# A change to a kernel

A Trainium2 kernel in Tile. Each change is traced through the code before it is run; then its result is given, and at the end why.

## The inputs

From the reference program:

~~~python
kernel_name = 'mk_prb_d1_jaxref_r4_55c6e7'
~~~

The reference program's inputs, by name, type and shape:

~~~text
L0_attn_hidden_states: float32 [4, 2048, 256]
L0_attn_Wq: float32 [256, 256]
L0_attn_Wk: float32 [256, 256]
L0_attn_Wv: float32 [256, 256]
L0_attn_conv_q: float32 [256, 4]
L0_attn_conv_k: float32 [256, 4]
L0_attn_conv_v: float32 [256, 4]
L0_attn_W_init: float32 [1, 16, 16, 16]
L0_attn_ln_gamma: float32 [16]
L0_attn_ln_beta: float32 [16]
L0_attn_Wg: float32 [256, 256]
L0_attn_Wo: float32 [256, 256]
L0_ffn_Wr: float32 [256, 16]
L0_ffn_br: float32 [16]
L0_ffn_W1: float32 [16, 256, 256]
L0_ffn_b1: float32 [16, 256]
L0_ffn_g1: float32 [16, 256]
L0_ffn_be1: float32 [16, 256]
L0_ffn_W2: float32 [16, 256, 256]
L0_ffn_b2: float32 [16, 256]
~~~

## The kernel

This version passes the check below. Parts that the changes do not touch are left out, as marked.

~~~python
from contextlib import ExitStack
import concourse.bass as bass
import concourse.tile as tile
from concourse import mybir
from concourse.masks import make_identity
from concourse._compat import with_exitstack
FP = mybir.dt.float32
I32 = mybir.dt.int32
AF = mybir.ActivationFunctionType
ALU = mybir.AluOpType
AX = mybir.AxisListType
PSUM = bass.MemoryType.PSUM
DRAM = bass.MemoryType.DRAM
PE = mybir.EngineType.PE
DVE = mybir.EngineType.DVE
P = 128
LN_EPS = 1e-5
L2_EPS = 1e-12
@with_exitstack
def titans_moe_kernel(
    ctx: ExitStack,
    tc: tile.TileContext,
# ... lines 23 to 25 left out
):
    nc = tc.nc
    B, L, D = x.shape
    N = B * L
    H = W_init.shape[1]
    DK = W_init.shape[2]
    E = Wr.shape[1]
    KS = conv_q.shape[1]
    HALO = KS - 1
    BLK = 512
    NB = N // BLK
    BPB = L // BLK
    NC = BLK // P
    NTT = N // P
    HH = H // 2
    NS = (2 * N + E * (P - 1)) // P
    xf = x.rearrange("b l d -> (b l) d")
    of = out.rearrange("b l d -> (b l) d")
    SPLIT = 12
    LANES = 3
    const = ctx.enter_context(tc.tile_pool(name="const", bufs=1))
    keep = ctx.enter_context(tc.tile_pool(name="keep", bufs=1))
    stp = ctx.enter_context(tc.tile_pool(name="stp", bufs=2))
    dram = ctx.enter_context(tc.tile_pool(name="dram", bufs=1, space=DRAM))
    pmm = ctx.enter_context(tc.tile_pool(name="pmm", bufs=6, space=PSUM))
    po = ctx.enter_context(tc.tile_pool(name="po", bufs=1, space=PSUM))
    pst = ctx.enter_context(tc.tile_pool(name="pst", bufs=1, space=PSUM))
    def bank():
        return pmm.tile([P, BLK], FP, name="mm")
    RW = D + 2
    xn_d = dram.tile([N, D], FP, name="xn_d")
    NQ = -(-NS // LANES)
    xs_d = dram.tile([P * NQ * LANES, RW], FP, name="xs_d")
    y_d = dram.tile([2 * N + LANES * P, D], FP, name="y_d")
    XB = 2 * BLK
    LATE = (NB - SPLIT) * XB
    SCR = NB * XB
    WSZ = E * 2 * D
    BIG = max(LATE + 2 * WSZ + E * D, SCR + 10 * XB)
    big = keep.tile([P, BIG], FP, name="big")
    SCRN = BIG - SCR
    assert SPLIT % BPB == 0
    scr = big[:, SCR:]
    TAIL = SCRN - 4 * BLK
# ... lines 70 to 75 left out
    def at(off, n):
        return big[:, off : off + n]
    def block_at(i):
        return (i - SPLIT) * XB if i >= SPLIT else LATE + i * XB
# ... lines 80 to 82 left out
    b1b = at(LATE + 2 * WSZ, E * D).rearrange("p (e k) -> p e k", e=E)
    def load_w(w, src, j, n, eng):
        es = slice(j * n, (j + 1) * n)
        eng.dma_start(
            out=w[:, es, :].rearrange("p e (a o) -> p e a o", a=2),
            in_=src[es].rearrange("e (a p) o -> p e a o", p=P),
        )
    def load_b1(j):
        es = bass.ts(j, E // 2)
        nc.sync.dma_start(
            out=b1b[:, es, :].rearrange("p e o -> p (e o)"),
            in_=b1[es].rearrange("e o -> (e o)").partition_broadcast(P),
        )
    ident = const.tile([P, P], FP, name="ident")
    make_identity(nc, ident)
    nhalf = const.tile([P, NC], FP, name="nhalf")
    nc.gpsimd.memset(nhalf, -0.5)
    row_i = const.tile([P, NTT, 2, 2], I32, name="row_i")
    nc.gpsimd.iota(
        row_i[:, :, :, 0], pattern=[[2 * P, NTT], [1, 2]], base=0, channel_multiplier=2
    )
    pos_i = const.tile([P, 2, NTT], I32, name="pos_i")
    et_i = const.tile([1, NS], I32, name="et_i")
    g1T = const.tile([P, E, 4], FP, name="g1T")
    wr = const.tile([P, 2, E], FP, name="wr")
    brb = const.tile([P, E], FP, name="brb")
    wT = {}
    def load_weight(n, w, eng):
        j = len(wT)
        wl = scr[:, TAIL - (j + 1) * 2 * D : TAIL - j * 2 * D].rearrange(
            "p (o i) -> p o i", o=2
        )
        wT[n] = const.tile([P, 2, D], FP, name=f"w{n}T")
        eng.dma_start(out=wl, in_=w.rearrange("(o p) i -> p o i", p=P))
        return wl
    def turn_weight(n, wl):
        pw = bank()
        for a in range(2):
            for o in range(2):
                nc.tensor.transpose(
                    pw[:, a * D + o * P : a * D + (o + 1) * P],
                    wl[:, o, bass.ts(a, P)], ident,
                )
        nc.scalar.copy(wT[n].rearrange("p a o -> p (a o)"), pw)
    cw = {n: const.tile([P, 2, KS], FP, name=f"c{n}") for n in "kqv"}
    bd = const.tile([P, P], FP, name="bd")
    nc.gpsimd.memset(bd, 1.0)
    bd3 = bd.rearrange("p (h d) -> p h d", d=DK)
    nc.gpsimd.affine_select(
        out=bd3, in_=bd3, pattern=[[-DK, HH], [0, DK]], compare_op=ALU.is_ge,
        fill=0.0, base=0, channel_multiplier=1,
    )
    nc.gpsimd.affine_select(
        out=bd3, in_=bd3, pattern=[[DK, HH], [0, DK]], compare_op=ALU.is_ge,
        fill=0.0, base=DK - 1, channel_multiplier=-1,
    )
    cz = const.tile([P, P], FP, name="cz")
    nc.gpsimd.memset(cz, 1.0)
    nc.gpsimd.affine_select(
        out=cz, in_=cz, pattern=[[1, P]], compare_op=ALU.is_ge,
        fill=0.0, base=0, channel_multiplier=-1,
    )
    ex = const.tile([P, NC, 2, P], FP, name="ex")
    exf = ex.rearrange("p c o q -> p (c o q)")
    nc.gpsimd.memset(exf, 1.0)
    ex3 = exf.rearrange("p (c h d) -> p c h d", c=NC, d=DK)
    nc.gpsimd.affine_select(
        out=ex3, in_=ex3, pattern=[[-32, NC], [-1, H], [0, DK]],
        compare_op=ALU.is_equal, fill=0.0, base=0, channel_multiplier=1,
    )
    tiny = const.tile([P, 1], FP, name="tiny")
    nc.gpsimd.memset(tiny, LN_EPS * L2_EPS)
    tiny2 = const.tile([P, 1], FP, name="tiny2")
    nc.gpsimd.memset(tiny2, L2_EPS)
    s0c = const.tile([P, 2, DK], FP, name="s0c")
    s0 = const.tile([P, 2, P], FP, name="s0")
    gb = const.tile([P, 2], FP, name="gb")
    def load_small():
        for n, w in (("k", conv_k), ("v", conv_v), ("q", conv_q)):
            nc.scalar.dma_start(out=cw[n], in_=w.rearrange("(a p) j -> p a j", p=P))
        nc.scalar.dma_start(
            out=s0c, in_=W_init[0].rearrange("(o h) k v -> (h k) o v", o=2)
        )
    def load_norm():
        for j, w in enumerate((ln_gamma, ln_beta)):
            for h in range(HH):
                nc.sync.dma_start(
                    out=gb[bass.ts(h, DK), j : j + 1],
                    in_=w.rearrange("(d o) -> d o", o=1),
                )
    hm = const.tile([P, HH], FP, name="hm")
    par = const.tile([P, 2], FP, name="par")
    cen = const.tile([P, P], FP, name="cen")
    hv = const.tile([P, 2, 2, 32], FP, name="hv")
    nc.gpsimd.memset(hv, 0.0)
    NVZ = 2
    vzs = [const.tile([P, 2 * H * 32], FP, name=f"vz{r}") for r in range(NVZ)]
    for t in vzs:
        nc.gpsimd.memset(t, 0.0)
    halo = {n: const.tile([P, 2, HALO], FP, name=f"halo_{n}") for n in "kqv"}
    none = const.tile([P, 4], FP, name="none")
    nc.gpsimd.memset(none, 0.0)
    czb = cz.unsqueeze(1).to_broadcast([P, 4, P])
    bdb = (
        bd.rearrange("p (r v) -> p r v", r=4).unsqueeze(1).to_broadcast([P, 2, 4, 32])
    )
    def more_constants():
        for n in "kqv":
            nc.vector.tensor_scalar(
                cw[n][:, :, KS - 1], cw[n][:, :, KS - 1], 1.0, None, ALU.add
            )
        nc.vector.tensor_copy(hm, bd3[:, :, 0])
        nc.vector.tensor_reduce(par, hm.rearrange("p (r j) -> p j r", j=2), AX.X, ALU.add)
        nc.vector.scalar_tensor_tensor(cen, bd, -1.0 / DK, ident, ALU.mult, ALU.add)
        for o in range(2):
            for z, f in enumerate((1.0 / DK, LN_EPS)):
                nc.vector.tensor_scalar(
                    hv[:, z, o, bass.ts(o, HH)], hm, f, None, ALU.mult
                )
        s0m = const.tile([P, 2], FP, name="s0m")
        nc.vector.tensor_reduce(s0m, s0c, AX.X, ALU.add)
        nc.vector.scalar_tensor_tensor(
            s0c, s0m.unsqueeze(2).to_broadcast([P, 2, DK]), -1.0 / DK, s0c,
            ALU.mult, ALU.add,
        )
        for o in range(2):
            nc.vector.tensor_tensor(
                s0[:, o, :].rearrange("p (h d) -> p h d", d=DK), bd3,
                s0c[:, o, :].unsqueeze(1).to_broadcast([P, HH, DK]), ALU.mult,
            )
    TE = NTT * E
    logit = scr[:, 0:TE].rearrange("p (t e) -> p t e", e=E)
    XT = NC * D
    assert TE + 3 * XT + 10 * D <= TAIL
    def x_at(i):
        return at(block_at(i), XB).rearrange("p (c d) -> p c d", c=NC)
    def xn_at(i):
        o_ = TE + i % 3 * XT
        return scr[:, o_ : o_ + XT].rearrange("p (c d) -> p c d", c=NC)
    def ln_load(i):
        for cs in ((0, 2), (2, 4)) if i == 0 else ((0, 4),):
            nc.sync.dma_start(
                out=x_at(i)[:, cs[0] : cs[1], :],
                in_=xf[i * BLK + cs[0] * P : i * BLK + cs[1] * P, :].rearrange(
                    "(c p) d -> p c d", p=P
                ),
            )
    def ln_norm(i, sp):
        xt, xn = x_at(i), xn_at(i)
        st = sp.tile([P, NC, 6], FP, name="st")
        mv = sp.tile([P, NC, 2], FP, name="mv")
        for c in range(NC):
            nc.vector.bn_stats(st[:, c, :], xt[:, c, :])
            nc.vector.bn_aggr(mv[:, c, :], st[:, c, :])
        ve = sp.tile([P, NC], FP, name="ve")
        nc.vector.tensor_scalar(ve, mv[:, :, 1], LN_EPS, None, ALU.add)
        rs = sp.tile([P, NC], FP, name="rs")
        nc.gpsimd.tensor_tensor(rs, ve, nhalf, ALU.pow)
        mr = sp.tile([P, NC], FP, name="mr")
        nc.vector.scalar_tensor_tensor(mr, mv[:, :, 0], -1.0, rs, ALU.mult, ALU.mult)
        for c in range(NC):
            if c % 2 == 0:
                nc.scalar.activation(
                    xn[:, c, :], xt[:, c, :], AF.Identity,
                    bias=mr[:, c : c + 1], scale=rs[:, c : c + 1],
                )
            else:
                nc.gpsimd.tensor_scalar(
                    xn[:, c, :], xt[:, c, :], rs[:, c : c + 1], mr[:, c : c + 1],
                    ALU.mult, ALU.add,
                )
        nc.sync.dma_start(
            out=xn_d[bass.ts(i, BLK), :].rearrange("(c p) d -> p c d", p=P), in_=xn
        )
    def ln_turn(i):
        xn = xn_at(i)
        for a in range(2):
            pt = bank()
            for c in range(NC):
                nc.tensor.transpose(
                    pt[:, bass.ts(c, P)], xn[:, c, bass.ts(a, P)], ident
                )
            nc.scalar.copy(xnT[i][:, a, :], pt)
    def ln_logits(i):
        pt = bank()
        for c in range(NC):
            for a in range(2):
                nc.tensor.matmul(
                    pt[:, bass.ts(c, E)], xnT[i][:, a, bass.ts(c, P)], wr[:, a, :],
                    start=(a == 0), stop=(a == 1),
                )
        nc.vector.tensor_tensor(
            logit[:, bass.ts(i, NC), :],
            pt[:, 0 : NC * E].rearrange("p (c e) -> p c e", e=E),
            brb.unsqueeze(1).to_broadcast([P, NC, E]), ALU.add,
        )
    def ln(n, sp):
        if n < NB:
            ln_norm(n, sp)
        if 0 <= n - 2 < NB:
            ln_logits(n - 2)
        if 0 <= n - 1 < NB:
            ln_turn(n - 1)
    def routing(qp):
        room = {"at": TE, "end": 7 * TE}
        def take(n):
            o_ = room["at"]
            room["at"] += n
            assert room["at"] <= room["end"]
            return scr[:, o_ : o_ + n]
        def big_():
            return take(TE).rearrange("p (t e) -> p t e", e=E)
        t, l2, sa, tot = big_(), big_(), big_(), big_()
        oh = [big_(), big_()]
        room["end"] = TAIL
        def small():
            return take(NTT)
        def over_e(t):
            return t.unsqueeze(2).to_broadcast([P, NTT, E])
        iom = take(E)
        nc.gpsimd.iota(
            iom, pattern=[[1, E]], base=-E, channel_multiplier=0,
            allow_small_or_imprecise_dtypes=True,
        )
        iomb = iom.unsqueeze(1).to_broadcast([P, NTT, E])
        ones = take(P)
        nc.gpsimd.memset(ones, 1.0)
        tri = take(P)
        nc.gpsimd.affine_select(
            out=tri, in_=ones, pattern=[[1, P]], compare_op=ALU.is_gt,
            fill=0.0, base=0, channel_multiplier=-1,
        )
        io64 = take(NTT)
        nc.gpsimd.iota(
            io64, pattern=[[P, NTT]], base=0, channel_multiplier=0,
            allow_small_or_imprecise_dtypes=True,
        )
        ios = take(NS)[0:1, :]
        nc.gpsimd.iota(
            ios, pattern=[[1, NS]], base=0, channel_multiplier=0,
            allow_small_or_imprecise_dtypes=True,
        )
        def first_max(src, k):
            m = small()
            nc.vector.tensor_reduce(m, src, AX.X, ALU.max)
            yield
            nc.vector.tensor_tensor(t, src, over_e(m), ALU.is_equal)
            yield
            nc.vector.tensor_tensor(t, t, iomb, ALU.mult)
            yield
            ix = small()
            nc.vector.tensor_reduce(ix, t, AX.X, ALU.min)
            yield
            nc.vector.tensor_tensor(oh[k], iomb, over_e(ix), ALU.is_equal)
            yield
            return m
        m1 = yield from first_max(logit, 0)
        nc.vector.scalar_tensor_tensor(l2, oh[0], -3.0e38, logit, ALU.mult, ALU.add)
        yield
        m2 = yield from first_max(l2, 1)
        msk = l2
        nc.vector.tensor_tensor(msk, oh[0], oh[1], ALU.add)
        hb = NTT // 2
        for j in range(2):
            pt = bank()
            nc.tensor.matmul(
                pt, ones, msk[:, bass.ts(j, hb), :], start=True, stop=True
            )
            nc.scalar.copy(
                tot[:, bass.ts(j, hb), :], pt.rearrange("p (t e) -> p t e", e=E)
            )
        yield
        def scan(src, n, mk):
            cur, s, r = src, 1, 0
            while s < n:
                nxt = mk(r)
                nc.vector.tensor_copy(nxt[:, 0:s], cur[:, 0:s])
                nc.vector.tensor_tensor(
                    nxt[:, s:n], cur[:, s:n], cur[:, 0 : n - s], ALU.add
                )
                yield
                cur, s, r = nxt, 2 * s, r + 1
            return cur
        inc = yield from scan(tot, NTT, lambda r: (sa, t)[r % 2])
        cnt = take(E)
        nc.vector.tensor_copy(cnt, inc[:, NTT - 1, :])
        pos = sa
        nc.vector.tensor_tensor(pos, inc, tot, ALU.subtract)
        yield
        for j in range(2):
            pt = bank()
            nc.tensor.matmul(pt, tri, msk[:, bass.ts(j, hb), :], start=True, stop=True)
            nc.vector.tensor_tensor(
                pos[:, bass.ts(j, hb), :], pos[:, bass.ts(j, hb), :],
                pt.rearrange("p (t e) -> p t e", e=E), ALU.add,
            )
        yield
        cmpt = tot.rearrange("p t e -> p (t e)").rearrange("p (e t) -> p e t", e=E)
        nc.vector.tensor_tensor(
            cmpt, cnt.unsqueeze(2).to_broadcast([P, E, NTT]),
            io64.unsqueeze(1).to_broadcast([P, E, NTT]), ALU.is_gt,
        )
        yield
        nt = take(E)
        nc.vector.tensor_reduce(nt, cmpt, AX.X, ALU.add)
        yield
        tend = yield from scan(nt, E, lambda r: take(E))
        base = take(E)
        nc.vector.tensor_tensor(base, tend, nt, ALU.subtract)
        nc.vector.tensor_scalar(base, base, float(P), None, ALU.mult)
        nc.vector.tensor_tensor(
            pos, pos, base.unsqueeze(1).to_broadcast([P, NTT, E]), ALU.add
        )
        yield
        posf = take(2 * NTT).rearrange("p (k t) -> p k t", k=2)
        for k in range(2):
            nc.vector.tensor_tensor(t, pos, oh[k], ALU.mult)
            yield
            nc.vector.tensor_reduce(posf[:, k, :], t, AX.X, ALU.add)
            yield
        nc.vector.tensor_copy(pos_i, posf)
        yield
        room["at"], room["end"] = 2 * TE, 5 * TE
        nc.vector.tensor_tensor(t, logit, over_e(m1), ALU.subtract)
        nc.scalar.activation(t, t, AF.Exp)
        e2 = small()
        nc.vector.tensor_tensor(e2, m2, m1, ALU.subtract)
        nc.scalar.activation(e2, e2, AF.Exp)
        yield
        sm = small()
        nc.vector.tensor_reduce(sm, t, AX.X, ALU.add)
        yield
        p1 = small()
        nc.vector.reciprocal(p1, sm)
        p2 = small()
        nc.vector.tensor_tensor(p2, e2, p1, ALU.mult)
        den = small()
        nc.vector.tensor_tensor(den, p1, p2, ALU.add)
        nc.vector.tensor_scalar(den, den, 1e-9, None, ALU.max)
        rden = small()
        nc.vector.reciprocal(rden, den)
        for k, p in enumerate((p1, p2)):
            nc.vector.tensor_tensor(row_i[:, :, k, 1].bitcast(FP), p, rden, ALU.mult)
        yield
        le = take(NS * E)[0:1, :].rearrange("p (s e) -> p s e", e=E)
        nc.vector.tensor_tensor(
            le, ios.unsqueeze(2).to_broadcast([1, NS, E]),
            tend[0:1, :].unsqueeze(1).to_broadcast([1, NS, E]), ALU.is_ge,
        )
        yield
        et = take(NS)[0:1, :]
        nc.vector.tensor_reduce(et, le, AX.X, ALU.add)
        nc.vector.tensor_scalar(et_i, et, float(E - 1), None, ALU.min)
        yield
    def name(ins):
        return ins.ins if isinstance(ins, bass.BassInstruction) else ins
    def wait_for(ins, others):
        for o in others:
            tc.add_manual_dep(
                name(ins), o.name,
                mybir.DependencyInfo(
                    mybir.DependencyClass.Sync, mybir.DependencyReason.DATA
                ),
                reason="rows of several scatters",
            )
    def scatter_rows(done, dst, index, src):
        ins = nc.gpsimd.indirect_dma_start(
            out=dst[:, :],
            out_offset=bass.IndirectOffsetOnAxis(ap=index, axis=0),
            in_=src,
            in_offset=None,
        )
        tc.keep_in_program_order(ins)
# ... lines 456 to 463 left out
    NXT = 7
# ... lines 465 to 467 left out
    ]
    assert NXT * 2 * RW <= WSZ // 2 and LANES * RW <= XB
    empty = at(LATE, LANES * RW).rearrange("p (q w) -> p q w", q=LANES)
    def load_rows(g):
        t = xt2[g % NXT]
        nc.sync.dma_start(
            out=t[:, :, 0:D],
            in_=xn_d[bass.ts(g, P), :].unsqueeze(1).to_broadcast([P, 2, D]),
        )
    def scatter():
        for g in range(NTT):
            t = xt2[g % NXT]
            tc.keep_in_program_order(
                nc.gpsimd.tensor_copy(
                    t[:, :, D : D + 2].bitcast(I32), row_i[:, g]
                )
            )
            for k in range(2):
                scatter_rows(xs_done, xs_d, pos_i[:, k, g : g + 1], t[:, k, :])
                if k == 1 and g + NXT < NTT:
                    load_rows(g + NXT)
                yield
    def empty_row():
        nc.gpsimd.memset(empty, 0.0)
        nc.gpsimd.iota(
            empty[:, :, D : D + 1].bitcast(I32), pattern=[[P, LANES], [1, 1]],
            base=2 * N, channel_multiplier=1,
        )
    A = {}
    G = {}
    state = {}
    todo = {"ln": 2, "route": None, "scatter": None}
    def tick():
        if todo["scatter"] is not None:
            if next(todo["scatter"], "end") == "end":
                todo["scatter"] = None
    def tick_behind(ins):
        if todo["scatter"] is not None:
            n = len(xs_done)
            tick()
            if len(xs_done) > n:
                wait_for(xs_done[-1], [name(ins)])
    def over_d(t, n):
        return t.unsqueeze(2).to_broadcast([P, n, DK])
    def values(t):
        return t.rearrange("p (a s d) -> p a s d", s=4, d=DK)[:, :, 0:4:3, :]
    def project(i, n, bp):
        a_ = A.setdefault(i, {})
        def work():
            return (
                bp.tile([P, HALO + BLK], FP, name="raw"),
                bp.tile([P, BLK], FP, name="acc"),
            )
        room = work()
        zT = bp.tile([P, 2, BLK], FP, name=f"{n}T", bufs=1 if n == "v" else 2)
        a_[n] = zT
        for o in range(2):
            raw, acc = room if o == 0 else work()
            pp = bank()
            for a in range(2):
                nc.tensor.matmul(
                    pp, wT[n][:, a, bass.ts(o, P)], xnT[i][:, a, :],
                    start=(a == 0), stop=(a == 1),
                )
            nc.scalar.copy(
                raw[:, 0:HALO], halo[n][:, o, :] if i % BPB > 0 else none[:, 0:HALO]
            )
            nc.scalar.copy(raw[:, HALO:], pp)
            if i % BPB < BPB - 1:
                nc.scalar.copy(halo[n][:, o, :], pp[:, BLK - HALO :])
            nc.scalar.activation(
                acc, pp, AF.Copy, scale=cw[n][:, o, KS - 1 : KS]
            )
            for j in range(KS - 1):
                nc.vector.scalar_tensor_tensor(
                    acc, raw[:, j : j + BLK], cw[n][:, o, j : j + 1], acc,
                    ALU.mult, ALU.add,
                )
            nc.scalar.activation(zT[:, o, :], acc, AF.Silu)
            tick()
    def keys(i, bp):
        a_ = A[i]
        kt = bp.tile([P, NC, D], FP, name="kt")
        ss = bp.tile([P, NC, H], FP, name="ss", bufs=1)
        for u in range(2):
            pt = bank()
            for c in range(2):
                for o in range(2):
                    nc.tensor.transpose(
                        pt[:, c * D + o * P : c * D + (o + 1) * P],
                        a_["k"][:, o, bass.ts(2 * u + c, P)], ident,
                    )
            nc.scalar.copy(kt[:, 2 * u : 2 * u + 2, :].rearrange("p c d -> p (c d)"), pt)
            sq = bp.tile([P, BLK], FP, name="sqk", bufs=1)
            nc.scalar.activation(sq, pt, AF.Square)
            nc.vector.tensor_reduce(
                ss[:, 2 * u : 2 * u + 2, :].rearrange("p c h -> p (c h)"),
                sq.rearrange("p (h d) -> p h d", d=DK), AX.X, ALU.add,
            )
        a_["kt"], a_["ss"] = kt, ss
    def keys_root(i, bp):
        ss = A[i]["ss"]
        nc.scalar.activation(ss, ss, AF.Sqrt, bias=tiny2)
    def keys_rest(i, bp):
        rn = bp.tile([P, NC, H], FP, name="rn")
        nc.vector.reciprocal(rn, A[i]["ss"])
        A[i]["rn"] = rn
    def vals(i, u):
        a_ = A[i]
        a_.setdefault("vz", [])
        pt = bank()
        for c in range(2):
            for o in range(2):
                nc.tensor.matmul(
                    pt[:, c * D + o * P : c * D + (o + 1) * P],
                    a_["v"][:, o, bass.ts(2 * u + c, P)], cen,
                    start=True, stop=True,
                )
        vz = vzs[(2 * i + u) % NVZ]
        rn = a_["rn"][:, 2 * u : 2 * u + 2, :].rearrange("p c h -> p (c h)")
        nc.vector.tensor_tensor(
            values(vz),
            pt.rearrange("p (a s d) -> p a s d", s=2, d=DK),
            over_d(rn, 2 * H).rearrange("p (a s) d -> p a s d", s=2),
            ALU.mult,
        )
        for c in range(2):
            a_["vz"].append(vz[:, c * H * 32 : (c + 1) * H * 32])
    def mask_q(g, cp):
        i, c = divmod(g, NC)
        qm = cp.tile([P, 2, 2, P], FP, name="qm")
        ins = nc.gpsimd.tensor_tensor(
            qm, A[i]["q"][:, :, bass.ts(c, P)].unsqueeze(2).to_broadcast([P, 2, 2, P]),
            par.unsqueeze(1).unsqueeze(3).to_broadcast([P, 2, 2, P]), ALU.mult,
        )
        if todo["scatter"] is not None or i >= SPLIT:
            tc.keep_in_program_order(ins)
        A[i].setdefault("qm", {})[c] = qm
        if c % 2 == 0:
            tick()
    def scores(g, cp):
# ... lines 609 to 620 left out
        for r in range(4):
            s = cp.tile([P, 2, 2, P], FP, name="sm", bufs=8)
# ... lines 623 to 630 left out
    def mix(g, bp, cp):
# ... lines 632 to 635 left out
        if in_seq == 0:
            state["p"] = pst.tile([P, 2, P], FP, name="st")[:, :, 0:32]
            state["s"] = s0
        pu = state["p"]
        if c % 2 == 0:
            a_["pso"] = po.tile([P, 2, 2, P], FP, name="pso")
# ... lines 642 to 669 left out
        if in_seq < BPB * NC - 1:
# ... lines 671 to 678 left out
            s2 = stp.tile([P, 2, P], FP, name="s")
# ... lines 680 to 685 left out
        if c == 0:
            a_["oc"] = bp.tile([P, 2, BLK], FP, name="oc", bufs=2)
# ... lines 688 to 692 left out
    def q_squares(i):
        for o in range(2):
            nc.scalar.activation(sqq[:, o, :], A[i]["q"][:, o, :], AF.Square)
    def sums(i, cs):
        pv = bank()
        for z, t in enumerate((osq, sqq)):
            for o in range(2):
                for c in cs:
                    nc.tensor.matmul(
                        pv[bass.ts(c, 32), 0:P], hv[:, z, o, :], t[:, o, bass.ts(c, P)],
                        start=(z == 0 and o == 0), stop=(z == 1 and o == 1),
                        skip_group_check=True,
                    )
        A[i]["pv"] = pv
    def sums_root(i, cs, bp):
        a_ = A[i]
        rows = slice(cs[0] * 32, (cs[-1] + 1) * 32)
        if "sd" not in a_:
            a_["sd"] = bp.tile([P, P], FP, name="sd", bufs=1)
        nc.scalar.activation(
            a_["sd"][rows, :], a_["pv"][rows, 0:P], AF.Sqrt, bias=tiny[rows, :]
        )
    def norm_root(i, cs):
        rows = slice(cs[0] * 32, (cs[-1] + 1) * 32)
        rs = A[i]["sd"]
        nc.vector.reciprocal(rs[rows, :], rs[rows, :])
# ... lines 719 to 721 left out
        to = slice(cs[0] * P, (cs[-1] + 1) * P)
        n = len(cs) * P
        rs = a_["sd"]
# ... lines 725 to 745 left out
    def rows2(t, u):
        return t[bass.ts(u, 2 * P), :].rearrange("(c p) d -> p c d", p=P)
    def y_at(u):
        return at(SCR + u % 3 * 4 * D, 4 * D).rearrange("p (c k d) -> p c k d", c=2, k=2)
    assert 12 * D <= TAIL
    def gather(u):
        ins = nc.sync.dma_start(
            out=y_at(u),
            in_=y_d[u * 4 * P : (u + 1) * 4 * P, :].rearrange(
                "(c p k) d -> p c k d", p=P, k=2
            ),
        )
        wait_for(ins, y_done[-LANES:])
    def ahead(u, cp):
        xr = cp.tile([P, 2, D], FP, name="xr")
        nc.sync.dma_start(out=xr, in_=rows2(xf, u))
        if 2 * u >= SPLIT * NC:
            gather(u)
        A[2 * u // NC].setdefault("xr", {})[u] = xr
    def project_out(u):
        i, c = divmod(2 * u, NC)
        a_ = A[i]
        xr = a_["xr"].pop(u)
        py = bank()
        for c_ in range(2):
            for o in range(2):
                nc.tensor.matmul(
                    py[:, bass.ts(c_, D)], a_["oc"][:, o, bass.ts(c + c_, P)],
                    wT["o"][:, o, :], start=(o == 0), stop=(o == 1),
                )
        nc.vector.tensor_tensor(xr, py.rearrange("p (c d) -> p c d", c=2), xr, ALU.add)
        if i >= SPLIT:
            for k in range(2):
                nc.vector.tensor_tensor(xr, xr, y_at(u)[:, :, k, :], ALU.add)
        nc.sync.dma_start(out=rows2(of, u), in_=xr)
        if c == NC - 2:
            del A[i]
    def finish_early():
        n = SPLIT * NC // 2
        for u in range(n + 2):
            for k, v in ((0, u), (1, u - 2)):
                if 0 <= v < n:
                    rows = bass.ts(v, 2 * P)
                    ins = nc.gpsimd.dma_start(
                        out=of[rows, :],
                        in_=y_d[v * 4 * P : (v + 1) * 4 * P, :].rearrange(
                            "(t k) d -> k t d", k=2
                        )[k],
                        accum_op=ALU.add,
                    )
                    tc.keep_in_program_order(ins)
                    wait_for(ins, y_done[-LANES:])
            yield
    def attention(first, last, bp, cp, beside):
        every = list(range(NC))
        project(first, "k", bp)
        beside(-4)
        keys(first, bp)
        keys_root(first, bp)
        keys_rest(first, bp)
        project(first, "v", bp)
        beside(-3)
        project(first, "q", bp)
        vals(first, 0)
        beside(-2)
        mask_q(first * NC, cp)
        project(first + 1, "k", bp)
        beside(-1)
        for st in range((last - first) * NC):
            g = first * NC + st
            i, c = divmod(g, NC)
            prev, more, more2 = i > first, i + 1 < last, i + 2 < last
            if c < NC - 1:
                mask_q(g + 1, cp)
            scores(g, cp)
            if st >= 1:
                mix(g - 1, bp, cp)
            if c == 0:
                vals(i, 1)
                if more:
                    project(i + 1, "v", bp)
            elif c == 1:
                if more:
                    keys(i + 1, bp)
                if prev:
                    sums(i - 1, every)
                if more:
                    project(i + 1, "q", bp)
                    keys_root(i + 1, bp)
                if prev:
                    sums_root(i - 1, every, bp)
                    norm_root(i - 1, every)
                if more:
                    keys_rest(i + 1, bp)
            elif c == 2:
                if more:
                    vals(i + 1, 0)
                if prev:
                    for j in range(NC // 2):
                        ahead((i - 1) * NC // 2 + j, cp)
                    norm_out(i - 1, every)
            else:
                if more:
                    mask_q(g + 1, cp)
                if more2:
                    project(i + 2, "k", bp)
                if prev:
                    for j in range(NC // 2):
                        project_out((i - 1) * NC // 2 + j)
                q_squares(i)
            beside(st)
        i = last - 1
        for cs in (every[:2], every[2:]):
            u = (i * NC + cs[0]) // 2
            ahead(u, cp)
            if cs[0] > 0:
                mix(last * NC - 1, bp, cp)
            sums(i, cs)
            sums_root(i, cs, bp)
            norm_root(i, cs)
            norm_out(i, cs)
            project_out(u)
        beside((last - first) * NC)
    with ExitStack() as ph:
        bp = ph.enter_context(tc.tile_pool(name="bp", bufs=2))
        cp = ph.enter_context(tc.tile_pool(name="cp", bufs=2))
        sp = ph.enter_context(tc.tile_pool(name="sp", bufs=2))
        qp = ph.enter_context(tc.tile_pool(name="qp", bufs=1))
        ln_load(0)
        nc.scalar.dma_start(out=wr, in_=Wr.rearrange("(a p) e -> p a e", p=P))
        nc.scalar.dma_start(out=brb, in_=br.partition_broadcast(P))
        wk = load_weight("k", Wk, nc.scalar)
        ln_load(1)
        wv = load_weight("v", Wv, nc.scalar)
        load_small()
        ws = []
        for i in range(2, NB):
            ln_load(i)
            if i < 5:
                ws.append(load_weight(*(("q", Wq), ("g", Wg), ("o", Wo))[i - 2], nc.sync))
        load_norm()
        ln(0, sp)
        turn_weight("k", wk)
        more_constants()
        ln(1, sp)
        turn_weight("v", wv)
        for n, w in zip("qgo", ws):
            turn_weight(n, w)
        def beside(st):
            if st == 4 * NC - 1:
                load_w(w1, W1, 0, E // 4, nc.sync)
            for j in range(1, 4):
                if st == (2 * j + 2) * NC + 2:
                    load_w(w1, W1, j, E // 4, nc.sync)
            if st == 10 * NC + 2:
                load_w(w2, W2, 0, E // 4, nc.sync)
            if todo["ln"] < NB + 2:
                for _ in range(2):
                    ln(todo["ln"], sp)
                    todo["ln"] += 1
                return
            if todo["route"] is None:
                todo["route"] = routing(qp)
            if st == NC + 2:
                empty_row()
            elif NC + 2 < st <= NC + 10:
                t0, t1 = (j * NQ // 8 for j in (st - NC - 3, st - NC - 2))
                for q in range(LANES):
                    nc.scalar.dma_start(
                        out=xs_d.rearrange("(t q p) w -> p q t w", q=LANES, p=P)[
                            :, q, t0:t1, :
                        ],
                        in_=empty[:, q, :].unsqueeze(1).to_broadcast([P, t1 - t0, RW]),
                    )
            if todo["route"] != "done":
                for _ in range(4):
                    if next(todo["route"], "end") == "end":
                        todo["route"] = "done"
                        for g in range(NXT):
                            load_rows(g)
                        load_b1(0)
                        load_b1(1)
                        break
            elif st >= NC + 10 and not xs_done and todo["scatter"] is None:
                todo["scatter"] = scatter()
        attention(0, SPLIT, bp, cp, beside)
        while todo["scatter"] is not None:
            tick()
    with ExitStack() as ph:
        mp = ph.enter_context(tc.tile_pool(name="mp", bufs=3, reuse_waits="tile"))
        wp = ph.enter_context(tc.tile_pool(name="wp", bufs=1, reuse_waits="tile"))
        M = {}
        def fetch(t):
            xg = mp.tile([P, RW], FP, name="xg", bufs=10)
            eng = nc.gpsimd if t < 4 else nc.sync
            ins = eng.dma_start(out=xg, in_=xs_d[bass.ts(t, P), :])
            wait_for(ins, xs_done[-LANES:])
            M[t] = {"xg": xg}
        for t in range(4):
            fetch(t)
        b2b = wp.tile([P, E, D], FP, name="b2b")
# ... lines 947 to 952 left out
        gl = wp.tile([E, 2, D], FP, name="gl")
        nc.sync.dma_start(out=gl[:, 0, :], in_=g1)
        nc.sync.dma_start(out=gl[:, 1, :], in_=be1)
        pg = bank()
        for j in range(2):
            for a in range(2):
                nc.tensor.transpose(
                    pg[:, bass.ts(2 * j + a, E)], gl[:, j, bass.ts(a, P)], ident[:E, :E]
                )
        nc.vector.tensor_copy(
# ... lines 963 to 965 left out
        def spare(t):
            pool, name = ((po, "pso"), (pst, "st"))[t % 2]
            return pool.tile([P, D], FP, name=f"pt{t % 2}", tag=name)
        def turn(t):
            d_ = M[t]
            pt = spare(t)
            for a in range(2):
                nc.tensor.transpose(pt[:, bass.ts(a, P)], d_["xg"][:, bass.ts(a, P)], ident)
            xT = mp.tile([P, 2, P], FP, name="xTs")
            nc.scalar.copy(xT.rearrange("p a t -> p (a t)"), pt[:, 0:D])
            d_["xT"] = xT
        def up(t):
# ... lines 978 to 995 left out
            hs = mp.tile([P, D], FP, name="hs")
# ... lines 997 to 1000 left out
            st = mp.tile([P, 6], FP, name="hst")
            nc.vector.bn_stats(st, hs)
            mv = mp.tile([P, 2], FP, name="hmv")
            nc.vector.bn_aggr(mv, st)
            ve = mp.tile([P, 1], FP, name="hve")
            nc.vector.tensor_scalar(ve, mv[:, 1:2], LN_EPS, None, ALU.add)
            rs = mp.tile([P, 1], FP, name="hrs")
            nc.gpsimd.tensor_tensor(rs, ve, nhalf[:, 0:1], ALU.pow)
            gt = mp.tile([P, 4], FP, name="gt", bufs=6)
# ... lines 1010 to 1013 left out
        def norm(t):
            d_ = M[t]
            hn = mp.tile([P, D], FP, name="hn")
            nc.vector.tensor_scalar(
                hn, d_["hs"], d_["mv"][:, 0:1], d_["rs"], ALU.subtract, ALU.mult
            )
            d_["hn"] = hn
        def bend(t):
            d_ = M[t]
            pt = bank()
            for a in range(2):
                nc.tensor.transpose(pt[:, bass.ts(a, P)], d_["hn"][:, bass.ts(a, P)], ident)
            hT = mp.tile([P, 2, P], FP, name="hTs")
            for a in range(2):
                nc.scalar.activation(
                    hT[:, a, :], pt[:, bass.ts(a, P)], AF.Gelu,
                    bias=d_["gt"][:, 2 + a : 3 + a], scale=d_["gt"][:, a : a + 1],
                )
            d_["hT"] = hT
        def down(t):
# ... lines 1034 to 1043 left out
            ys = mp.tile([P, D], FP, name="ys", bufs=5)
# ... lines 1045 to 1049 left out
        def ship(t):
            d_ = M.pop(t)
            xg, ys = d_["xg"], d_["ys"]
            nc.scalar.activation(ys, ys, AF.Copy, scale=xg[:, D + 1 : D + 2])
            scatter_rows(y_done, y_d, xg[:, D : D + 1].bitcast(I32), ys)
        with tc.manual_schedule(engines={PE, DVE, mybir.EngineType.Activation}):
# ... lines 1056 to 1062 left out
    with ExitStack() as ph:
        bp = ph.enter_context(tc.tile_pool(name="bp2", bufs=2, reuse_waits="tile"))
        cp = ph.enter_context(tc.tile_pool(name="cp2", bufs=2, reuse_waits="tile"))
        early = finish_early()
        def beside2(st):
            for _ in range(1 if st % 2 else 2):
                next(early, None)
# ... lines 1070 to 1072 left out
_INS = [
# ... lines 1074 to 1079 left out
_OUTS = [((4, 2048, 256), "float32")]
def kernel(**inputs):
# ... lines 1082 to 1088 left out
    for name in _INS:
        a = _np.ascontiguousarray(inputs[name])
        arrays[f"in_{name}_dram"] = a
        args.append(nc.dram_tensor(f"in_{name}_dram", a.shape, _mybir.dt.from_np(a.dtype), kind="ExternalInput").ap())
    for i, (shape, dtype) in enumerate(_OUTS):
        dt = _mybir.dt.from_np(_np.dtype(dtype))
        args.append(nc.dram_tensor(f"out_{i}_dram", shape, dt, kind="ExternalOutput").ap())
# ... lines 1096 to 1101 left out
~~~

## The check

Each version is built for the chip and then run in the instruction-level simulator with its race detector on. The run must end, and the outputs must be finite and agree with the reference within bounds. A version can fail by a data race, a semaphore race, a deadlock, NaN or inf, wrong values, a read of memory that it has not written, or a refusal by the build. The simulator fills memory that was never written with NaN and refuses most reads of bytes that still belong to an earlier tile. Tile gives a tile its slot at its first write; tiles of one tag take their slots in the order in which the code first writes them, while other ready work may be reordered; a deadlock over slots is found when the kernel is built.

## Change 1, to the kernel above

~~~diff
--- before.py
+++ after.py
@@ -144,12 +144,6 @@
     )
     ex = const.tile([P, NC, 2, P], FP, name="ex")
     exf = ex.rearrange("p c o q -> p (c o q)")
-    nc.gpsimd.memset(exf, 1.0)
-    ex3 = exf.rearrange("p (c h d) -> p c h d", c=NC, d=DK)
-    nc.gpsimd.affine_select(
-        out=ex3, in_=ex3, pattern=[[-32, NC], [-1, H], [0, DK]],
-        compare_op=ALU.is_equal, fill=0.0, base=0, channel_multiplier=1,
-    )
     tiny = const.tile([P, 1], FP, name="tiny")
     nc.gpsimd.memset(tiny, LN_EPS * L2_EPS)
     tiny2 = const.tile([P, 1], FP, name="tiny2")
@@ -174,11 +168,8 @@
     par = const.tile([P, 2], FP, name="par")
     cen = const.tile([P, P], FP, name="cen")
     hv = const.tile([P, 2, 2, 32], FP, name="hv")
-    nc.gpsimd.memset(hv, 0.0)
     NVZ = 2
     vzs = [const.tile([P, 2 * H * 32], FP, name=f"vz{r}") for r in range(NVZ)]
-    for t in vzs:
-        nc.gpsimd.memset(t, 0.0)
     halo = {n: const.tile([P, 2, HALO], FP, name=f"halo_{n}") for n in "kqv"}
     none = const.tile([P, 4], FP, name="none")
     nc.gpsimd.memset(none, 0.0)
@@ -186,6 +177,15 @@
     bdb = (
         bd.rearrange("p (r v) -> p r v", r=4).unsqueeze(1).to_broadcast([P, 2, 4, 32])
     )
+    def late_constants():
+        for t in vzs:
+            nc.gpsimd.memset(t, 0.0)
+        nc.gpsimd.memset(exf, 1.0)
+        ex3 = exf.rearrange("p (c h d) -> p c h d", c=NC, d=DK)
+        nc.gpsimd.affine_select(
+            out=ex3, in_=ex3, pattern=[[-32, NC], [-1, H], [0, DK]],
+            compare_op=ALU.is_equal, fill=0.0, base=0, channel_multiplier=1,
+        )
     def more_constants():
         for n in "kqv":
             nc.vector.tensor_scalar(
@@ -227,8 +227,9 @@
                     "(c p) d -> p c d", p=P
                 ),
             )
-    def ln_norm(i, sp):
-        xt, xn = x_at(i), xn_at(i)
+    LN = {}
+    def ln_stats(i, sp):
+        xt = x_at(i)
         st = sp.tile([P, NC, 6], FP, name="st")
         mv = sp.tile([P, NC, 2], FP, name="mv")
         for c in range(NC):
@@ -238,6 +239,10 @@
         nc.vector.tensor_scalar(ve, mv[:, :, 1], LN_EPS, None, ALU.add)
         rs = sp.tile([P, NC], FP, name="rs")
         nc.gpsimd.tensor_tensor(rs, ve, nhalf, ALU.pow)
+        LN[i] = mv, rs
+    def ln_norm(i, sp):
+        xt, xn = x_at(i), xn_at(i)
+        mv, rs = LN.pop(i)
         mr = sp.tile([P, NC], FP, name="mr")
         nc.vector.scalar_tensor_tensor(mr, mv[:, :, 0], -1.0, rs, ALU.mult, ALU.mult)
         for c in range(NC):
@@ -277,12 +282,14 @@
             brb.unsqueeze(1).to_broadcast([P, NC, E]), ALU.add,
         )
     def ln(n, sp):
+        if 1 <= n - 1 < NB:
+            ln_norm(n - 1, sp)
+        if 0 <= n - 3 < NB:
+            ln_logits(n - 3)
+        if 1 <= n - 2 < NB:
+            ln_turn(n - 2)
         if n < NB:
-            ln_norm(n, sp)
-        if 0 <= n - 2 < NB:
-            ln_logits(n - 2)
-        if 0 <= n - 1 < NB:
-            ln_turn(n - 1)
+            ln_stats(n, sp)
     def routing(qp):
         room = {"at": TE, "end": 7 * TE}
         def take(n):
@@ -292,7 +299,8 @@
             return scr[:, o_ : o_ + n]
         def big_():
             return take(TE).rearrange("p (t e) -> p t e", e=E)
-        t, l2, sa, tot = big_(), big_(), big_(), big_()
+        t, l2, pos = big_(), big_(), big_()
+        tot = take(TE)
         oh = [big_(), big_()]
         room["end"] = TAIL
         def small():
@@ -312,16 +320,16 @@
             out=tri, in_=ones, pattern=[[1, P]], compare_op=ALU.is_gt,
             fill=0.0, base=0, channel_multiplier=-1,
         )
-        io64 = take(NTT)
+        nc.gpsimd.tensor_tensor(tri, tri, ones, ALU.subtract)
+        go = pos.rearrange("p t e -> p (t e)")
+        nc.gpsimd.memset(go, 1.0)
+        nc.gpsimd.memset(go.rearrange("p (e t) -> p e t", e=E)[:, :, 0:1], 0.0)
+        ios = take(2)
         nc.gpsimd.iota(
-            io64, pattern=[[P, NTT]], base=0, channel_multiplier=0,
+            ios, pattern=[[P * P, 2]], base=0, channel_multiplier=P,
             allow_small_or_imprecise_dtypes=True,
         )
-        ios = take(NS)[0:1, :]
-        nc.gpsimd.iota(
-            ios, pattern=[[1, NS]], base=0, channel_multiplier=0,
-            allow_small_or_imprecise_dtypes=True,
-        )
+        assert NS <= 2 * P
         def first_max(src, k):
             m = small()
             nc.vector.tensor_reduce(m, src, AX.X, ALU.max)
@@ -349,50 +357,42 @@
                 pt, ones, msk[:, bass.ts(j, hb), :], start=True, stop=True
             )
             nc.scalar.copy(
-                tot[:, bass.ts(j, hb), :], pt.rearrange("p (t e) -> p t e", e=E)
+                tot.rearrange("p (e t) -> p t e", e=E)[:, bass.ts(j, hb), :],
+                pt.rearrange("p (t e) -> p t e", e=E),
             )
         yield
-        def scan(src, n, mk):
-            cur, s, r = src, 1, 0
-            while s < n:
-                nxt = mk(r)
-                nc.vector.tensor_copy(nxt[:, 0:s], cur[:, 0:s])
-                nc.vector.tensor_tensor(
-                    nxt[:, s:n], cur[:, s:n], cur[:, 0 : n - s], ALU.add
-                )
-                yield
-                cur, s, r = nxt, 2 * s, r + 1
-            return cur
-        inc = yield from scan(tot, NTT, lambda r: (sa, t)[r % 2])
-        cnt = take(E)
-        nc.vector.tensor_copy(cnt, inc[:, NTT - 1, :])
-        pos = sa
-        nc.vector.tensor_tensor(pos, inc, tot, ALU.subtract)
+        nc.vector.tensor_tensor_scan(tot, go, tot, 0.0, ALU.mult, ALU.add)
+        yield
+        inc = tot.rearrange("p (e t) -> p e t", e=E)
+        nt, tend, base = take(E), take(E), take(E)
+        nc.vector.tensor_scalar(
+            nt, inc[:, :, NTT - 1], 1.0 / P, 0.5 - 0.5 / P, ALU.mult, ALU.add
+        )
+        nc.vector.tensor_scalar(nt, nt, 8388608.0, None, ALU.add)
+        nc.vector.tensor_scalar(nt, nt, -8388608.0, float(P), ALU.add, ALU.mult)
+        nc.vector.tensor_tensor_scan(tend, ones[:, 0:E], nt, 0.0, ALU.mult, ALU.add)
+        nc.vector.tensor_tensor(base, tend, nt, ALU.subtract)
         yield
         for j in range(2):
             pt = bank()
-            nc.tensor.matmul(pt, tri, msk[:, bass.ts(j, hb), :], start=True, stop=True)
+            nc.tensor.matmul(pt, tri, msk[:, bass.ts(j, hb), :], start=True, stop=False)
+            nc.tensor.matmul(
+                pt, ones[0:1, :], base[0:1, :].unsqueeze(1).to_broadcast([1, hb, E]),
+                start=False, stop=True,
+            )
             nc.vector.tensor_tensor(
-                pos[:, bass.ts(j, hb), :], pos[:, bass.ts(j, hb), :],
+                pos[:, bass.ts(j, hb), :],
+                inc[:, :, bass.ts(j, hb)].rearrange("p e t -> p t e"),
                 pt.rearrange("p (t e) -> p t e", e=E), ALU.add,
             )
-        yield
-        cmpt = tot.rearrange("p t e -> p (t e)").rearrange("p (e t) -> p e t", e=E)
+        le = take(2 * E).rearrange("p (c e) -> p c e", c=2)
         nc.vector.tensor_tensor(
-            cmpt, cnt.unsqueeze(2).to_broadcast([P, E, NTT]),
-            io64.unsqueeze(1).to_broadcast([P, E, NTT]), ALU.is_gt,
-        )
-        yield
-        nt = take(E)
-        nc.vector.tensor_reduce(nt, cmpt, AX.X, ALU.add)
-        yield
-        tend = yield from scan(nt, E, lambda r: take(E))
-        base = take(E)
-        nc.vector.tensor_tensor(base, tend, nt, ALU.subtract)
-        nc.vector.tensor_scalar(base, base, float(P), None, ALU.mult)
-        nc.vector.tensor_tensor(
-            pos, pos, base.unsqueeze(1).to_broadcast([P, NTT, E]), ALU.add
-        )
+            le, ios.unsqueeze(2).to_broadcast([P, 2, E]),
+            tend.unsqueeze(1).to_broadcast([P, 2, E]), ALU.is_ge,
+        )
+        et = take(2)
+        nc.vector.tensor_reduce(et, le, AX.X, ALU.add)
+        nc.vector.tensor_scalar(et, et, float(E - 1), None, ALU.min)
         yield
         posf = take(2 * NTT).rearrange("p (k t) -> p k t", k=2)
         for k in range(2):
@@ -402,6 +402,12 @@
             yield
         nc.vector.tensor_copy(pos_i, posf)
         yield
+        pt = bank()
+        for j in range(2):
+            nc.tensor.matmul(
+                pt[0:1, bass.ts(j, P)], et[:, j : j + 1], ident, start=True, stop=True
+            )
+        nc.scalar.copy(et_i, pt[0:1, 0:NS])
         room["at"], room["end"] = 2 * TE, 5 * TE
         nc.vector.tensor_tensor(t, logit, over_e(m1), ALU.subtract)
         nc.scalar.activation(t, t, AF.Exp)
@@ -424,16 +430,6 @@
         for k, p in enumerate((p1, p2)):
             nc.vector.tensor_tensor(row_i[:, :, k, 1].bitcast(FP), p, rden, ALU.mult)
         yield
-        le = take(NS * E)[0:1, :].rearrange("p (s e) -> p s e", e=E)
-        nc.vector.tensor_tensor(
-            le, ios.unsqueeze(2).to_broadcast([1, NS, E]),
-            tend[0:1, :].unsqueeze(1).to_broadcast([1, NS, E]), ALU.is_ge,
-        )
-        yield
-        et = take(NS)[0:1, :]
-        nc.vector.tensor_reduce(et, le, AX.X, ALU.add)
-        nc.vector.tensor_scalar(et_i, et, float(E - 1), None, ALU.min)
-        yield
     def name(ins):
         return ins.ins if isinstance(ins, bass.BassInstruction) else ins
     def wait_for(ins, others):
@@ -496,7 +492,7 @@
     A = {}
     G = {}
     state = {}
-    todo = {"ln": 2, "route": None, "scatter": None}
+    todo = {"ln": 3, "route": None, "scatter": None}
     def tick():
         if todo["scatter"] is not None:
             if next(todo["scatter"], "end") == "end":
@@ -796,21 +792,24 @@
                     tc.keep_in_program_order(ins)
                     wait_for(ins, y_done[-LANES:])
             yield
-    def attention(first, last, bp, cp, beside):
+    def attention(first, last, bp, cp, beside, more=lambda n: None):
         every = list(range(NC))
-        project(first, "k", bp)
-        beside(-4)
-        keys(first, bp)
-        keys_root(first, bp)
-        keys_rest(first, bp)
-        project(first, "v", bp)
-        beside(-3)
-        project(first, "q", bp)
-        vals(first, 0)
-        beside(-2)
-        mask_q(first * NC, cp)
-        project(first + 1, "k", bp)
-        beside(-1)
+        with tc.manual_schedule(engines={DVE}):
+            project(first, "k", bp)
+            more("v")
+            beside(-4)
+            keys(first, bp)
+            keys_root(first, bp)
+            keys_rest(first, bp)
+            project(first, "v", bp)
+            more("q")
+            beside(-3)
+            project(first, "q", bp)
+            vals(first, 0)
+            beside(-2)
+            mask_q(first * NC, cp)
+            project(first + 1, "k", bp)
+            beside(-1)
         for st in range((last - first) * NC):
             g = first * NC + st
             i, c = divmod(g, NC)
@@ -884,13 +883,22 @@
             if i < 5:
                 ws.append(load_weight(*(("q", Wq), ("g", Wg), ("o", Wo))[i - 2], nc.sync))
         load_norm()
-        ln(0, sp)
-        turn_weight("k", wk)
-        more_constants()
-        ln(1, sp)
-        turn_weight("v", wv)
-        for n, w in zip("qgo", ws):
-            turn_weight(n, w)
+        with tc.manual_schedule(
+            engines={PE, DVE, mybir.EngineType.Activation, mybir.EngineType.Pool}
+        ):
+            ln_stats(0, sp)
+            ln_norm(0, sp)
+            turn_weight("k", wk)
+            ln_turn(0)
+            ln_stats(1, sp)
+            more_constants()
+            late_constants()
+        ws = dict(zip("qgo", ws), v=wv)
+        def more(n):
+            for w in (n, "g", "o") if n == "q" else n:
+                turn_weight(w, ws[w])
+            if n == "v":
+                ln(2, sp)
         def beside(st):
             if st == 4 * NC - 1:
                 load_w(w1, W1, 0, E // 4, nc.sync)
@@ -899,7 +907,7 @@
                     load_w(w1, W1, j, E // 4, nc.sync)
             if st == 10 * NC + 2:
                 load_w(w2, W2, 0, E // 4, nc.sync)
-            if todo["ln"] < NB + 2:
+            if todo["ln"] < NB + 3:
                 for _ in range(2):
                     ln(todo["ln"], sp)
                     todo["ln"] += 1
@@ -928,7 +936,7 @@
                         break
             elif st >= NC + 10 and not xs_done and todo["scatter"] is None:
                 todo["scatter"] = scatter()
-        attention(0, SPLIT, bp, cp, beside)
+        attention(0, SPLIT, bp, cp, beside, more)
         while todo["scatter"] is not None:
             tick()
     with ExitStack() as ph:
~~~

### Trace

1. The diff in order.
   - The `ex` memset and affine_select leave the top level; `ex` stays a const tile.
   - `nc.gpsimd.memset(hv, 0.0)` leaves, and so does the memset loop over `vzs`.
   - `late_constants()` is new: memset of `vzs`, memset and affine_select of `exf`.
   - `ln_norm` is split into `ln_stats` and `ln_norm`, joined by the dict `LN`; `ln(n)` is skewed by one more trip.
   - `routing` changes its scratch takes: `pos`, flat `tot`, `go`, `ios` of 2 columns, `tri` minus `ones`, two `tensor_tensor_scan`s, a K=1 matmul into the same bank, and `et` by tile column turned into `et_i` through PSUM.
   - `todo["ln"]` starts at 3 and the bound becomes `NB + 3`.
   - `attention` takes `more`; its prologue sits under `manual_schedule(engines={DVE})`.
   - The preamble runs under a manual schedule of PE, DVE, Activation and Pool; `turn_weight` of v, q, g, o moves into `more(n)`.

2. Sizes. `x` is 4 by 2048 by 256, so N = 8192, BLK = 512, NB = 16, NTT = 64, hb = 32. A bank of 512 holds `hb * E`, so E = 16 and TE = 1024. `values(vz)` has 2·H·32 columns as a·4·DK, against 512 = a·2·DK from PSUM; hence H = 16, DK = 16, HH = 8. NS = (16384 + 2032) // 128 = 143, below 256.

3. `ex` and `vzs`. Who fills them before their first reader? `late_constants()` is called in the preamble before `attention`. `vals(first, 0)` writes `values(vz)` afterwards in program order and the zero gaps come from `nc.gpsimd.memset(t, 0.0)`. For `ex`, the memset and affine_select run on Pool with the same operands, only later; Tile tracks the accesses. Both have a writer ahead of use.

4. `hv`. Which line zeroes it now? The removed hunk has `-    nc.gpsimd.memset(hv, 0.0)`. `late_constants` has only `for t in vzs` and `exf`. `more_constants` writes `hv[:, z, o, bass.ts(o, HH)]`: for o = 0 columns 0 to 7, for o = 1 columns 8 to 15, in each z. Of 2·2·32 = 128 columns per partition, 4·8 = 32 are written. Columns 8 to 31 of o = 0, and columns 0 to 7 and 16 to 31 of o = 1, have no writer in the printed lines.

5. Are those columns read? `sums` issues `nc.tensor.matmul(pv[bass.ts(c, 32), 0:P], hv[:, z, o, :], t[:, o, ...])`, whose stationary operand is all 32 columns. First trip z = 0, o = 0: output rows 8 to 31 of each 32-row strip use unwritten weights. Next, o = 1: rows 0 to 7 and 16 to 31 use unwritten weights and are accumulated onto the first group. After both, rows 0 to 7 hold good plus bad, rows 8 to 15 bad plus good, rows 16 to 31 bad. No row of `pv` is clean, for every c and both z.

6. Could something cover it? `hv` is `const.tile([P, 2, 2, 32], FP, name="hv")` in a pool with bufs=1 and its own name, so no other tile's write lands there under that name. The omitted parts of `scores`, `mix` and `norm_out` are not shown; a zeroing there is nothing the printed code points to, and the base kernel put that job in the deleted line. The first `sums` call is at `c == 1` with `prev`, that is i = 1, and it reads them. `sums_root` then takes the Sqrt of whole rows, `norm_root` the reciprocal; NaN fill would spread over every norm factor. The read itself is of never-written bytes.

7. Does anything fail earlier? The layernorm skew: `ln(2)` runs `ln_norm(1)` on the `LN[1]` set by `ln_stats(1)`, no turn of 0 (done in the preamble), then `ln_stats(2)`. `ln(3)` in `beside(-4)`: norm 2, logits 0, turn 1, stats 3. The last, `ln(18)`, runs logits 15; the counter goes 3, 5, ..., 17, then 19, eight calls. `sp` has two slots; `mv` and `rs` of i are popped before the tiles of i + 1 are written. `project(1, "k")` follows `beside(-4)`, which turned block 1. No slot cycle shows.

8. Weights: `more("v")` turns v before `project(first, "v")`; `more("q")` turns q, g, o before `project(first, "q")`. The staging regions, 10·D columns below TAIL, stay clear of the three xn buffers by `assert TE + 3 * XT + 10 * D <= TAIL`. Routing reuses scratch only later, and Tile orders that.

9. Manual orders. PE: weight k, then the transposes of block 0, which wait for `ln_norm(0)` on Activation and Pool; those wait on `rs`, issued earlier on Pool. Activation copies k's weight between. DVE in the prologue follows producer order as written. No engine precedes its own producer, so no cycle is visible.

10. Routing. `go` lies in `pos`; the scan reads it before `pos` is written, in program order with a dependency. Go is 0 at t = 0 of each expert, so the scan restarts there. `inc` is inclusive by tile; `tri - ones` subtracts the rows at or after a token, giving the exclusive place. `nt` is c/128 + 0.5 − 1/256, rounded by the 2^23 add: c = 1 gives 0.504, to 1; c = 128 gives 1.496, to 1; c = 0 gives 0.496, to 0. This is ceil, then times 128. `ios` holds 128·p and 16384 + 128·p, compared with `tend` in rows. Pool touches no PSUM, as the Trainium skill's PSUM page demands; ScalarE copies the 4-byte `et_i` from PSUM. The K=1 matmul accumulates onto the same bank with start=False after the start=True one, as that page describes for has_written.

11. Forecast weighing. Steps 7 to 10 leave no fault. Step 4 is certain on every schedule, for no write of the rest of `hv` remains. The first sign is the matmul in `sums` reading bytes never written; the same fault may instead be reported as NaN, so a read of unwritten memory ranks first and NaN second.

Verdict before the run: it reads memory that it has not written, or goes out of bounds (chance of passing: 3 in 100).

### Result

The version read memory that it had not written, or went out of bounds.

~~~text
RuntimeError: Attempt to read data for sbuf tensor hv_114 (id: 29) accessed memory that's partially uninitialized
~~~

## Trying a fix

Steps 4 and 5 found this fault: `hv_114`, "partially uninitialized", is the tile `hv` with 32 of its 128 columns written, read by the matmul in `sums`. A memset of `hv` must precede the `tensor_scalar` writes; `late_constants` runs after them, so `more_constants` gets it.

~~~diff
--- before.py
+++ after.py
@@ -195,4 +195,5 @@
         nc.vector.tensor_reduce(par, hm.rearrange("p (r j) -> p j r", j=2), AX.X, ALU.add)
         nc.vector.scalar_tensor_tensor(cen, bd, -1.0 / DK, ident, ALU.mult, ALU.add)
+        nc.gpsimd.memset(hv, 0.0)
         for o in range(2):
             for z, f in enumerate((1.0 / DK, LN_EPS)):
~~~

The memset fills all 128 columns before the four `tensor_scalar` writes set 32 of them, and Tile orders those writes behind it. Under the manual schedule Pool reaches it after the `pow` of `ln_stats(1)`, whose VectorE input comes earlier, so no cycle arises. No space is added. The other moved memsets still precede their readers. What remains is a fault in the new routing or layernorm skew that the first error hid. Chance of passing: 88 in 100.

The patched version passed the check.

The run confirms that a full fill of `hv` ahead of the partial writes cures the fault, with the rest of the change kept; the patched version was not run on a chip. Nothing of the deferral is given up, but VectorE's writes to `hv` now wait for a memset that Pool issues after the `pow` of `ln_stats(1)`. The memset's old top-level place, right after the tile, should also serve.

## Why change 1 failed

The rule that decides is the check's own: the simulator refuses most reads of bytes that no instruction has written, this matmul's among them, and a write to part of a tile leaves the rest unwritten. Before the change the deleted top-level memset filled the whole of `hv`, and `more_constants` only overlaid each head's columns, so the zeros kept each head's sum in its own row.

A chip could give wrong results too (not run). The code accumulates o = 0 and o = 1 into the same `pv` rows, so whatever SBUF held in the unwritten columns would be multiplied by the squares and added into rows 0 to 15, which hold the heads' sums.

The trace in hindsight. The forecast was right. Step 4 decided it, by listing what `late_constants` fills and counting the written columns; step 5 followed the read into `sums`, and the message confirms the tensor.

Step 10 holds at "`tri - ones` subtracts the rows at or after a token". `tri` keeps 1 where the free index q is greater than partition p (`ALU.is_gt`, multiplier -1), so after subtracting `ones` it is -1 where p is at or after q.

Step 6 left the hidden parts of `scores`, `mix` and `norm_out` open; the result settles that nothing there filled `hv` before the refused read. The patched version passes with the rest of the change, which bears out the finding of steps 7 to 10 that no second fault shows, in the simulator only.

To carry over. When a change moves initialising fills into a later helper, match each deleted memset with a line, in the helper or elsewhere, that fills the tile ahead of its readers and of any write that it must not erase, and for any tile left without one compare the columns still written with the columns its readers take.
